# A change to a kernel

A Trainium2 kernel in raw Bass. Each change is traced through the code before it is run; then its result is given, and at the end why.

## The inputs

The reference program's inputs, by name, type and shape:

~~~text
x: float32 [16, 256, 256]
ctx_1024: float32 [16, 77, 256]
L0_attn_w_qkv: float32 [768, 256]
L0_attn_w_out: float32 [256, 256]
L0_attn_b_out: float32 [256]
L0_xattn_Wq: float32 [256, 256]
L0_xattn_bq: float32 [256]
L0_xattn_Wk: float32 [256, 256]
L0_xattn_bk: float32 [256]
L0_xattn_Wv: float32 [256, 256]
L0_xattn_bv: float32 [256]
L0_ffn_ln1_weight: float32 [256]
L0_ffn_ln1_bias: float32 [256]
L0_ffn_ln2_weight: float32 [256]
L0_ffn_ln2_bias: float32 [256]
L0_ffn_qkv_weight: float32 [384, 256]
L0_ffn_proj_weight: float32 [256, 256]
L0_ffn_router_weight: float32 [8, 256]
L0_ffn_moe_w1: float32 [8, 256, 512]
L0_ffn_moe_w2: float32 [8, 512, 256]
~~~

## The kernel

This version passes the check below. Parts that the changes do not touch are left out, as marked.

~~~python
from contextlib import ExitStack
import numpy as np
import concourse.bass as bass
from concourse import mybir
F32 = mybir.dt.float32
F32R = mybir.dt.float32r
BF16 = mybir.dt.bfloat16
I32 = mybir.dt.int32
U32 = mybir.dt.uint32
ALU = mybir.AluOpType
ACT = mybir.ActivationFunctionType
AX = mybir.AxisListType.X
# ... lines 13 to 25 left out
E, F = 8, 512
# ... lines 27 to 34 left out
class Steps:
# ... lines 36 to 47 left out
    def repeat(self, count, per):
        entry = self.base + self.n
        with self.eng.Fori(0, count) as j:
# ... lines 51 to 53 left out
        self.base, self.n = entry + count * per, 0
# ... lines 55 to 72 left out
class Memory:
    def __init__(self, nc, stack, prefix):
        self.nc, self.stack, self.prefix = nc, stack, prefix
    def sb(self, name, shape, dt=F32):
        return self.stack.enter_context(self.nc.sbuf_tensor(f"{self.prefix}_{name}", shape, dt))
    def ps(self, name, shape):
        return self.stack.enter_context(self.nc.psum_tensor(f"{self.prefix}_{name}", shape, F32))
    def sem(self, name):
        return self.stack.enter_context(self.nc.semaphore(f"{self.prefix}_{name}"))
# ... lines 82 to 97 left out
def context_keys(nc, mem_all, dram, const, kept):
# ... lines 99 to 103 left out
    with ExitStack() as stack:
# ... lines 105 to 124 left out
        with nc.Block() as block:
            @block.sync
            def _(sp):
# ... lines 128 to 139 left out
            def _(act):
# ... lines 141 to 161 left out
            def _(dve):
# ... lines 163 to 181 left out
            def _(pe):
# ... lines 183 to 203 left out
def two_attentions(nc, mem_all, dram, const, kept, keep):
    with ExitStack() as stack:
# ... lines 206 to 269 left out
        def plain_repeat(eng):
            def repeat(count):
                with eng.Fori(0, count) as j:
                    yield j
            return repeat
        with nc.Block() as block:
            @block.sync
            def _(sp):
# ... lines 278 to 322 left out
            def _(pool):
# ... lines 324 to 327 left out
                def root(which, turns):
# ... lines 329 to 331 left out
                    nc.gpsimd.tensor_tensor(rstd[which][:, :], var[which][:, :], const["minus_half"][:, 0:T], ALU.pow)\
# ... lines 333 to 337 left out
                def step(k):
# ... lines 339 to 351 left out
                    if old.there:
# ... lines 353 to 365 left out
                        nc.gpsimd.tensor_tensor(x2[old.par][:, :, D], own_var[:, :], const["minus_half"][:, 0:T], ALU.pow)\
# ... lines 367 to 370 left out
            def _(act):
# ... lines 372 to 442 left out
            def _(dve):
# ... lines 444 to 454 left out
                def diagonal(n):
                    dve.wait_ge(sum_mm, n.n + 1)
                    wait(dve, num_mm, n.n)
                    blocks = bcast(const["head_mask"][:, :].unsqueeze(2), [P, 8, HD])
# ... lines 459 to 462 left out
                    for c in range(C):
                        ins = nc.vector.tensor_scalar(kv_sum[:, c, P:], const["head_mask"][:, :], p_sum[:, c, P:P + 1],
# ... lines 465 to 550 left out
                pipeline(step, lambda count: steps.repeat(count, 2 * 19))
            @block.tensor
            def _(pe):
# ... lines 554 to 590 left out
                def turn_att(n):
                    pe.wait_ge(att_ready, n.n + 1)
                    wait(pe, s_ready[0], n.n)
                    for t in range(T):
                        for c in range(C):
                            ins = nc.tensor.transpose(p_att[:, c, t * P:(t + 1) * P], att[:, t, c * P:(c + 1) * P],
                                                      const["identity"][:, :])
# ... lines 598 to 606 left out
                def turn_x1(n):
                    pe.wait_ge(x1_ready, n.n + 1)
                    pe.wait_ge(diag_ready, upto(n.n + 2))
                    for t in range(T):
                        for c in range(C):
                            ins = nc.tensor.transpose(p_x1[:, c, t * P:(t + 1) * P], x1[n.par][:, t, c * P:(c + 1) * P],
                                                      const["identity"][:, :])
# ... lines 614 to 623 left out
                def turn_prob(n):
# ... lines 625 to 627 left out
                    for t in range(T):
                        ins = nc.tensor.transpose(p_p[0:CTX, t * P:(t + 1) * P], prob[:, t, :], const["identity"][:, :])
# ... lines 630 to 673 left out
                pipeline(step, plain_repeat(pe))
class Banks:
    def __init__(self, m, name, banks, order):
        self.banks = banks
        self.full = [m.sem(f"{name}_full{i}") for i in range(len(banks))]
        self.free = [m.sem(f"{name}_free{i}") for i in range(len(banks))]
        self.order = {what: n for n, what in enumerate(order)}
        assert len(self.order) == len(order)
    def turn(self, *what):
        n = self.order[what]
        return n % len(self.banks), n // len(self.banks)
    def fill(self, pe, *what):
        bank, turn = self.turn(*what)
        wait(pe, self.free[bank], turn)
        return self.banks[bank], self.full[bank]
    def wait_full(self, eng, *what):
        bank, turn = self.turn(*what)
        eng.wait_ge(self.full[bank], turn + 1)
    def read(self, eng, *what):
        self.wait_full(eng, *what)
        bank, _ = self.turn(*what)
        return self.banks[bank], self.free[bank]
    def wait_read(self, eng, *what):
        bank, turn = self.turn(*what)
        eng.wait_ge(self.free[bank], turn + 1)
class Region:
    def __init__(self, nc, start, kbytes):
        self.nc, self.start, self.end = nc, start, start + kbytes * 1024
    def place(self, name, kbyte, shape, dt=F32):
        offset = self.start + int(kbyte * 1024)
        assert offset + 4 * int(np.prod(shape[1:])) <= self.end
        return self.nc.alloc_sbuf_tensor_at(f"region_{name}", shape, dt, offset=offset)
def part(words, at, *dims):
    size = int(np.prod(dims))
    names = [f"d{i}" for i in range(len(dims))]
    return words[:, at:at + size].rearrange(f"p ({' '.join(names)}) -> p {' '.join(names)}", **dict(zip(names, dims)))
class ExpertWeights:
    def __init__(self, nc, m, keep, w1_hi, w2_hi):
        self.nc, self.keep = nc, keep
        self.high = {"w1": w1_hi, "w2": w2_hi}
        self.low = {n: keep[n][:, :, :].bitcast(F32R) for n in ("w1", "w2")}
        self.per = {"w1": C, "w2": K4}
        self.high_made = {n: m.sem(f"{n}_high") for n in ("w1", "w2")}
        self.split = {n: m.sem(f"{n}_split") for n in ("w1", "w2")}
    def make_high(self, name, e):
        rows = slice(e * self.per[name], (e + 1) * self.per[name])
        self.nc.scalar.activation(self.high[name][:, rows, :], self.keep[name][:, rows, :], ACT.Copy).then_inc(self.high_made[name], 1)
    def make_low(self, dve, name, e):
        dve.wait_ge(self.high_made[name], e + 1)
        rows = slice(e * self.per[name], (e + 1) * self.per[name])
        self.nc.vector.tensor_tensor(self.low[name][:, rows, :], self.keep[name][:, rows, :],
                                     self.high[name][:, rows, :].bitcast(F32), ALU.subtract).then_inc(self.split[name], 1)
def second_half(nc, dram, const, keep):
    with ExitStack() as stack:
        m = Memory(nc, stack, "half")
        place = Region(nc, REGION_START, REGION_KB).place
        keep["place"] = place
        keep["banks"] = [m.ps(f"bank{i}", [P, 512]) for i in range(8)]
        weights = ExpertWeights(nc, m, keep, place("w1_hi", 0, [P, E * C, F], F32R), place("w2_hi", 32, [P, E * K4, D], F32R))
        early = range(E - 1)
        attention = batch_axis_attention(nc, Memory(nc, stack, "ba"), dram, const, keep, weights, early)
        moe = experts(nc, Memory(nc, stack, "ex"), dram, const, keep, weights)
        assert nc.sbuf_base <= REGION_START
        with nc.Block() as block:
            @block.sync
            def _(sp):
                moe["sync"](sp)
            @block.gpsimd
            def _(pool):
                attention["gpsimd"](pool)
                moe["gpsimd"](pool)
            @block.scalar
            def _(act):
                attention["scalar"](act)
                moe["scalar"](act)
            @block.vector
            def _(dve):
                attention["vector"](dve)
                moe["vector"](dve)
            @block.tensor
# ... lines 754 to 759 stand in the diff
            nc.gpsimd.indirect_dma_start(
                out=dram["dispatched"], out_offset=bass.IndirectOffsetOnAxis(ap=keep["slot_u"][g % SENDS][:, u, k:k + 1], axis=0),
                in_=keep["xh2"][g % SENDS][:, u, :], in_offset=None).then_inc(keep["scattered"][g % SENDS], 16)
def batch_axis_attention(nc, m, dram, const, keep, weights, early):
    BLK = P // B
    HALF = P // 2
    w_qkv, w_proj, w_router, ln1_w, ln1_b, ln2_w, ln2_b = (
        keep[n] for n in ("w_qkv2", "w_proj", "w_router", "ln1_w", "ln1_b", "ln2_w", "ln2_b"))
    prefix, ones, ident_b, hidden_keys, own_kv = (const[n] for n in ("prefix", "ones", "ident_b", "hidden_keys", "own_kv"))
    stats_h, mv_h = m.sb("stats_h", [P, NI, 6]), m.sb("mv_h", [P, NI, 2])
    var, mean = m.sb("var", [P, NI]), m.sb("mean", [P, NI])
    rstd_h, shift_h = m.sb("rstd_h", [P, NI]), m.sb("shift_h", [P, NI])
    place = keep["place"]
    xh1 = place("xh1", 28, [P, NI, D])
    xn_t = place("xn_t", 32, [P, C, NI * P])
    q_t = [place(f"q_t{i}", 36 + 4 * i, [P, 2, BLK, REP, B]) for i in range(2)]
    k_diag = [place(f"k_diag{i}", 44 + 4 * i, [P, 2, BLK, KV, B]) for i in range(2)]
    v_turned = place("v_turned", 52, [P, BLK, 2, KV, B])
    v_diag = [place(f"v_diag{i}", 56 + 4 * i, [P, BLK, P]) for i in range(2)]
    prob = [place(f"prob{i}", 64 + 2 * i, [P, 32, B]) for i in range(2)]
    top, total, rec = ([m.sb(f"{n}{i}", [P, 32]) for i in range(2)] for n in ("top", "total", "rec"))
    prob_t = place("prob_t", 68, [P, 2, 4, P])
    o_t = place("o_t", 72, [P, REP, 2, P])
    h_rows = place("h_rows", 76, [P, NI, D])
    xh2_t = place("xh2_t", 80, [P, C, NI, P])
    gelu_sample = m.sb("gelu_sample", [P, E])
    logits = m.sb("logits", [P, NI, E])
    best = m.sb("best", [P, NI, 8])
    best_at = m.sb("best_at", [P, NI, 8], U32)
    shifted = m.sb("shifted", [P, NI, E + 2])
    gate_sum = m.sb("gate_sum", [P, NI])
    gate_rec = m.sb("gate_rec", [P, NI])
    picked = m.sb("picked", [P, NI + 1, E], BF16)
    place = m.sb("place", [P, NI, E])
    masked = m.sb("masked", [P, NI, 2, E])
    hot = m.sb("hot", [P, NI, 2, E])
    slot = m.sb("slot", [P, NI, 2])
    tokens = m.sb("tokens", [P, TILES])
    tail_no = m.sb("tail_no", [P, 2])
    xh2, slot_u, count, experts, segments, one_e, tile_no, tail = (
        keep[n] for n in ("xh2", "slot_u", "count", "experts", "segments", "one_e", "tile_no", "tail"))
    resid, x2_out = keep["resid"], keep["x2_out"]
    def there(g):
        return 0 <= g < GROUPS
    order = []
    for n in range(-2, GROUPS + 1):
        for what, g, parts in (("s", n, 2), ("kv", n + 1, 1), ("q", n + 1, 2), ("p", n, 2), ("x", n + 2, 2), ("o", n, 2),
                               ("v", n + 1, 2), ("a", n, 2), ("h", n - 1, 2)):
            order += [(what, g, i) for i in range(parts) if there(g)]
    bank_of = Banks(m, "bank", keep["banks"][:7], order)
    p_r = keep["banks"][7]
    names = ("pool_const h_var h_rstd xh1_ready k_ready v_turned shift_done exp_done prob_ready "
             "h_ready keep_done xh2_ready logits_mm shifted_ready gates_exp picked_ready place_mm slots_ready "
             "pool_step dve_step").split()
    s = {n: m.sem(n) for n in names}
    keep["keep_done"] = s["keep_done"]
    def gpsimd_program(pool):
        done = s["pool_const"]
        nc.gpsimd.iota(experts[:, :], [[1, E]], base=0, channel_multiplier=0,
                       allow_small_or_imprecise_dtypes=True).then_inc(done, 1)
        nc.gpsimd.iota(segments[:, :], [[SEGMENT, E]], base=0, channel_multiplier=0,
                       allow_small_or_imprecise_dtypes=True).then_inc(done, 1)
        nc.gpsimd.memset(picked[:, NI, :], 0.0).then_inc(done, 1)
        nc.gpsimd.memset(count[:, :], 0.0).then_inc(done, 1)
        nc.gpsimd.memset(one_e[:, :], 1.0).then_inc(done, 1)
        nc.gpsimd.memset(tail[:, :, :], 0.0).then_inc(done, 1)
        nc.gpsimd.iota(tail_no[:, :], [[P, 2]], base=2 * TOKENS, channel_multiplier=1,
                       allow_small_or_imprecise_dtypes=True).then_inc(done, 1)
        nc.gpsimd.iota(tile_no[:, :], [[1, MOE_TILES]], base=0, channel_multiplier=0,
                       allow_small_or_imprecise_dtypes=True).then_inc(done, 1)
        nc.gpsimd.iota(tokens[:, :], [[1, TILES]], base=0, channel_multiplier=TILES,
                       allow_small_or_imprecise_dtypes=True).then_inc(done, 1)
        pool.wait_ge(done, 9)
        nc.gpsimd.memset(tail[:, :, D + 1:D + 3], -1.0).then_inc(done, 1)
        nc.gpsimd.tensor_copy(tail[:, :, D:D + 1], tail_no[:, :].unsqueeze(2)).then_inc(done, 1)
        steps = Steps(pool, s["pool_step"])
        def root(g):
            wait_apart(pool, s["h_var"], g + 1)
            steps.chain(nc.gpsimd.tensor_scalar(var[:, :], mv_h[:, :, 1], EPS, None, ALU.add))
            wait(pool, s["xh2_ready"], g)
            steps.chain(nc.gpsimd.tensor_tensor(rstd_h[:, :], var[:, :], const["minus_half"][:, :], ALU.pow))
# ... lines 841 to 976 left out
    def vector_program(dve):
# ... lines 978 to 982 left out
        def keys(g):
            bank_of.wait_full(dve, "kv", g, 0)
            bank = bank_of.banks[bank_of.turn("kv", g, 0)[0]]
# ... lines 986 to 1034 left out
            steps.need(added[g])
            dve.sem_inc(free, 1)
            dve.sem_inc(s["h_ready"], 1)
        def route_pick(g):
            if g == 0:
                dve.wait_ge(s["pool_const"], 11)
            dve.wait_ge(s["logits_mm"], g + 1)
            steps.need_apart(steps.mark(nc.vector.tensor_copy(logits[:, :, :],
                                                              p_r[:, 0:NI * E].rearrange("p (u e) -> p u e", e=E))))
            for u in range(NI):
                last = steps.mark(nc.vector.max(best[:, u, :], logits[:, u, :]))
            steps.need_apart(last)
            leader = best[:, :, 0:1]
            wait(dve, s["slots_ready"], g)
            steps.mark(nc.vector.tensor_tensor(shifted[:, :, 0:E], logits[:, :, :], bcast(leader, [P, NI, E]),
                                               ALU.subtract))
            steps.need(steps.mark(nc.vector.tensor_tensor(shifted[:, :, E:E + 2], best[:, :, 0:2],
                                                          bcast(leader, [P, NI, 2]), ALU.subtract)))
            dve.sem_inc(s["shifted_ready"], 1)
            for u in range(NI):
                last = steps.mark(nc.vector.max_index(best_at[:, u, :], best[:, u, :], logits[:, u, :]))
            steps.need(last)
            rows = xh2[g % SENDS]
            chosen = rows[:, :, D + 1:D + 3]
            steps.mark(nc.vector.tensor_copy(rows[:, :, D:D + 1], tokens[:, g * NI:(g + 1) * NI].unsqueeze(2)))
            steps.chain(nc.vector.tensor_copy(chosen, best_at[:, :, 0:2]))
            for k in range(2):
                last = steps.mark(nc.vector.tensor_tensor(hot[:, :, k, :], bcast(chosen[:, :, k:k + 1], [P, NI, E]),
                                                          bcast(experts[:, :].unsqueeze(1), [P, NI, E]), ALU.is_equal))
            steps.need(last)
            nc.vector.tensor_tensor(picked[:, 0:NI, :], hot[:, :, 0, :], hot[:, :, 1, :], ALU.add)\
                .then_inc(s["picked_ready"], 1)
        def route_slots(g):
            dve.wait_ge(s["gates_exp"], g + 1)
            steps.chain(nc.vector.tensor_reduce(gate_sum[:, :], shifted[:, :, 0:E], AX, ALU.add))
            steps.chain(nc.vector.reciprocal(gate_rec[:, :], gate_sum[:, :]))
            steps.mark(nc.vector.tensor_tensor(xh2[g % SENDS][:, :, D + 3:D + 5], shifted[:, :, E:E + 2],
                                               bcast(gate_rec[:, :].unsqueeze(2), [P, NI, 2]), ALU.mult))
            dve.wait_ge(s["place_mm"], g + 1)
            places = p_r[:, NI * E:(2 * NI + 1) * E].rearrange("p (u e) -> p u e", e=E)
            steps.chain(nc.vector.tensor_tensor(place[:, :, :], places[:, 0:NI, :],
                                                bcast(count[:, :].unsqueeze(1), [P, NI, E]), ALU.add))
            steps.mark(nc.vector.tensor_tensor(count[:, :], places[:, NI, :], count[:, :], ALU.add))
            steps.chain(nc.vector.tensor_tensor(place[:, :, :], place[:, :, :],
                                                bcast(segments[:, :].unsqueeze(1), [P, NI, E]), ALU.add))
            steps.chain(nc.vector.tensor_tensor(masked[:, :, :, :], bcast(place[:, :, :].unsqueeze(2), [P, NI, 2, E]),
                                                hot[:, :, :, :], ALU.mult))
            steps.chain(nc.vector.tensor_reduce(slot[:, :, :], masked[:, :, :, :], AX, ALU.add))
            nc.vector.tensor_copy(slot_u[g % SENDS][:, :, :], slot[:, :, :]).then_inc(s["slots_ready"], 1)
        for e in early:
            weights.make_low(dve, "w1", e)
        for par in range(2):
            dve.wait_ge(x2_out[par], B // 2 * T * 16)
        for n in range(-1, GROUPS):
            if there(n):
                score_top(n, 0)
                score_top(n, 1)
                normalise_prob(n, 0)
                normalise_prob(n, 1)
            if there(n + 1):
                keys(n + 1)
                values(n + 1)
            if there(n - 1):
                second_statistics(n - 1)
            if there(n - 2):
                route_pick(n - 2)
                if n == GROUPS - 1:
                    route_slots(n - 2)
            if there(n):
                add(n, 0)
                add(n, 1)
            if there(n - 2) and n < GROUPS - 1:
                route_slots(n - 2)
        second_statistics(GROUPS - 1)
        route_pick(GROUPS - 2)
        route_slots(GROUPS - 2)
        weights.make_low(dve, "w1", E - 1)
        weights.make_low(dve, "w2", 0)
        route_pick(GROUPS - 1)
        route_slots(GROUPS - 1)
# ... lines 1115 to 1120 stand in the diff
                bank, full = bank_of.fill(pe, what, g, c)
                for u in range(NI):
                    ins = nc.tensor.transpose(bank[:, u * P:(u + 1) * P], rows[:, u, c * P:(c + 1) * P], ident[:, :])
                ins.then_inc(full, 1)
        def project(g):
            for c in range(C):
                bank_of.wait_read(pe, "x", g, c)
            def features(out, which):
                for c in range(C):
                    tiles = xn_t[:, c, :].rearrange("p (y i n) -> p y i n", y=2, i=2)
                    for i in range(2):
                        ins = nc.tensor.matmul(out[HALF * i:HALF * (i + 1), :], w_qkv[:, c, which * HALF:(which + 1) * HALF],
                                               tiles[:, :, i, :], start=(c == 0), stop=(c == C - 1))
                return ins
            bank, full = bank_of.fill(pe, "kv", g, 0)
            features(bank[:, 0:256], REP)
            features(bank[:, 256:512], REP + 1).then_inc(full, 1)
            for j in range(2):
                bank, full = bank_of.fill(pe, "q", g, j)
                features(bank[:, 0:256], 2 * j)
                features(bank[:, 256:512], 2 * j + 1).then_inc(full, 1)
        def scores(g):
            pe.wait_ge(s["k_ready"], g + 1)
            for j in range(2):
                bank_of.wait_read(pe, "q", g, j)
            fills = [bank_of.fill(pe, "s", g, i) for i in range(2)]
            for i, (bank, _) in enumerate(fills):
                nc.tensor.matmul(bank[:, :], ident_b[:, :], hidden_keys[:, :], start=True, stop=False)
            for b2 in range(BLK // 2):
                for ip in range(2):
                    cols = slice((b2 * 2 + ip) * HALF, (b2 * 2 + ip + 1) * HALF)
                    for x in range(2):
                        for i, (bank, full) in enumerate(fills):
                            half = slice(HALF * i, HALF * (i + 1))
                            ins = nc.tensor.matmul(
                                bank[HALF * x:HALF * (x + 1), cols],
                                q_t[g % 2][half, ip, 2 * b2 + x, :, :].rearrange("p r t -> p (r t)"),
                                k_diag[g % 2][half, ip, 2 * b2 + x, :, :].rearrange("p k t -> p (k t)"),
                                start=False, stop=(b2, ip) == (BLK // 2 - 1, 1))
                            if (b2, ip, x) == (BLK // 2 - 1, 1, 1):
                                ins.then_inc(full, 1)
        def turn_prob(g, i):
            pe.wait_ge(s["prob_ready"], 2 * g + i + 1)
            bank, full = bank_of.fill(pe, "p", g, i)
            for b2 in range(4):
                ins = nc.tensor.transpose(bank[:, b2 * P:(b2 + 1) * P],
                                          prob[i][:, b2 * 8:(b2 + 1) * 8, :].rearrange("p n t -> p (n t)"), ident[:, :])
            ins.then_inc(full, 1)
        def turn_values(g):
            pe.wait_ge(s["v_turned"], g + 1)
            for j in range(2):
                bank, full = bank_of.fill(pe, "v", g, j)
                for b in range(4):
                    ins = nc.tensor.transpose(bank[:, b * P:(b + 1) * P],
                                              v_turned[:, 4 * j + b, :, :, :].rearrange("p i k t -> p (i k t)"), ident[:, :])
                ins.then_inc(full, 1)
        def outputs(g):
            for i in range(2):
                bank_of.wait_read(pe, "p", g, i)
                bank_of.wait_read(pe, "v", g, i)
            fills = [bank_of.fill(pe, "o", g, y) for y in range(2)]
            for b in range(BLK):
                for i in range(2):
                    for y, (bank, full) in enumerate(fills):
                        half = slice(HALF * y, HALF * (y + 1))
                        ins = nc.tensor.matmul(bank[HALF * i:HALF * (i + 1), b * HALF:(b + 1) * HALF],
                                               v_diag[g % 2][half, b, HALF * i:HALF * (i + 1)],
                                               prob_t[half, i, b // 2, HALF * (b % 2):HALF * (b % 2 + 1)], start=True, stop=True)
                        if (b, i) == (BLK - 1, 1):
                            ins.then_inc(full, 1)
        def attended(g):
            for y in range(2):
                bank_of.wait_read(pe, "o", g, y)
            fills = [bank_of.fill(pe, "a", g, i) for i in range(2)]
            for y in range(2):
                for r in range(REP):
                    for i, (bank, full) in enumerate(fills):
                        half = slice(HALF * i, HALF * (i + 1))
                        ins = nc.tensor.matmul(bank[:, y * D:(y + 1) * D], o_t[half, r, y, :], w_proj[half, r, :],
                                               start=(r == 0), stop=(r == REP - 1))
                        if (y, r) == (1, REP - 1):
                            ins.then_inc(full, 1)
        def route(g):
# ... lines 1204 to 1206 left out
            for u in range(NI):
                for c in range(C):
                    ins = nc.tensor.matmul(p_r[:, u * E:(u + 1) * E], xh2_t[:, c, u, :], w_router[:, c, :],
                                           start=(c == 0), stop=(c == C - 1))
            ins.then_inc(s["logits_mm"], 1)
        def count_places(g):
            pe.wait_ge(s["picked_ready"], g + 1)
            places = p_r[:, NI * E:(2 * NI + 1) * E]
# ... lines 1215 to 1250 left out
def experts(nc, m, dram, const, keep, weights):
    count, experts, segments, one_e, tile_no = (keep[n] for n in ("count", "experts", "segments", "one_e", "tile_no"))
    n_tiles, up_to, before = m.sb("n_tiles", [P, E]), m.sb("up_to", [P, E]), m.sb("before", [P, E])
# ... lines 1254 to 1274 left out
    banks = keep["banks"]
    p_x = banks[0][:, 0:C * P].rearrange("p (c n) -> p c n", n=P)
    p_h, p_y = banks[1:3], banks[5:7]
    p_t = [bank[:, 0:K4 // 2 * P].rearrange("p (c n) -> p c n", n=P) for bank in banks[3:5]]
    names = ("table_ready token_ready tails_ready tails_out x_mm x_ready x_high x_split h_mm "
# ... lines 1280 to 1307 left out
    def end_pool(pool):
        for j, (first, wide) in enumerate(TURNS):
# ... lines 1310 to 1316 left out
            nc.gpsimd.tensor_tensor(en_rstd[par][:, 0:wide], en_var[par][:, 0:wide], const["minus_half"][:, 0:wide], ALU.pow)\
# ... lines 1318 to 1361 left out
    def plain_repeat(eng):
        def repeat(count):
            with eng.Fori(0, count) as j:
                yield j
        return repeat
    def sync_program(sp):
        sp.wait_ge(s["tails_ready"], 1)
        with sp.Fori(0, E) as e:
            row = sp.value_load(tail_i[0:1, bass.ds(e, 1)], min_val=0, max_val=E * SEGMENT - 2 * P)
            sp.dma_start(dram["dispatched"][bass.ds(row, 2 * P), :].rearrange("(t p) d -> p t d", p=P),
                         keep["tail"][:, :, :]).then_inc(s["tails_out"], 16)
        sp.wait_ge(s["tails_out"], 16 * E)
# ... lines 1374 to 1434 left out
    def vector_program(dve):
        V = nc.vector
        steps = Steps(dve, s["dve_step"])
        def tile_table():
            steps.chain(V.tensor_scalar(count_i[:, :], count[:, :], float(P - 1), None, ALU.add))
# ... lines 1440 to 1443 left out
            steps.chain(V.tensor_tensor(tail_row[:, :], count[:, :], segments[:, :], ALU.add))
# ... lines 1445 to 1498 left out
        def first(turn, t, par):
            for i in range(2):
                copy_token(0, i)
                split_x(i, i)
            for e in range(E // 2, E):
                weights.make_low(dve, "w2", e)
            gates_and_homes(0, 0)
            gates_and_homes(1, 1)
            copy_token(1, 0)
            split_hidden(t, par)
            split_x(t + 2, par)
        def step(turn, t, par, more=True):
            y_gated(turn if par else turn - 1, t - 1, 1 - par)
            gates_and_homes(t + 1, 1 - par)
            if more:
                copy_token(turn + 1, par)
            split_hidden(t, par)
            if more:
                split_x(t + 2, par)
        def end(turn, t, par):
            y_gated(turn if par else turn - 1, t - 1, 1 - par)
            split_hidden(t, par)
            y_gated(turn, t, par)
        moe_pipeline(first, step, end, lambda count: steps.repeat(count, 2 * 4))
        end_vector(dve, steps)
    def tensor_program(pe):
        def turn_x(turn, t, par):
            pe.wait_ge(xm_in[par], turn * 16 + 16)
            wait(pe, s["x_ready"], t)
            for c in range(C):
                ins = nc.tensor.transpose(p_x[:, c, :], xm[par][:, c * P:(c + 1) * P], const["identity"][:, :])
            ins.then_inc(s["x_mm"], 1)
        def pairs(hi, lo, w_hi, w_lo, per, expert):
            own_hi, own_lo = (w[:, bass.ds(expert * per, per), :] for w in (w_hi, w_lo))
            return [((hi[:, c, :], lo[:, c, :]), (own_hi[:, c, :], own_lo[:, c, :])) for c in range(per)]
        def up(t, par, expert):
            pe.wait_ge(s["x_split"], t + 1)
            wait(pe, s["hid_ready"], t - 1)
            split_products(nc, p_h[par][:, :], pairs(x_hi[par], x_lo[par], w1_hi, w1_lo, C, expert))\
                .then_inc(s["h_mm"], 1)
        def turn_hidden(t, par):
            pe.wait_ge(s["hid_ready"], t + 1)
            wait(pe, s["hid_split"], 2 * t)
            for half in range(2):
                for c in range(K4 // 2):
                    cols = slice((half * K4 // 2 + c) * P, (half * K4 // 2 + c + 1) * P)
                    ins = nc.tensor.transpose(p_t[half][:, c, :], hid[par][:, cols], const["identity"][:, :])
                ins.then_inc(s["t_mm"], 1)
        def down(t, par, expert):
            wait(pe, s["y_ready"], t - 1)
            parts = pairs(hid_hi[par], hid_lo[par], w2_hi, w2_lo, K4, expert)
            for half, cs in enumerate(HALVES):
                pe.wait_ge(s["hid_split"], 2 * t + half + 1)
                ins = split_products(nc, p_y[par][:, 0:D], parts[cs], start=(half == 0), stop=(half == 1))
            ins.then_inc(s["y_mm"], 1)
        expert_reg = [pe.alloc_register(f"expert{i}") for i in range(2)]
        def read_expert(t, par):
            pe.reg_load(expert_reg[par], expert_i[0:1, bass.ds(t, 1)])
        def expert_of(par):
            return pe.snap(expert_reg[par], min_val=0, max_val=E - 1)
        def first(turn, t, par):
            turn_x(0, 0, 0)
            turn_x(0, 1, 1)
            read_expert(0, 0)
            read_expert(1, 1)
            pe.wait_ge(weights.split["w1"], E)
            up(0, 0, expert_of(0))
            turn_hidden(0, 0)
            turn_x(1, 2, 0)
            up(1, 1, expert_of(1))
            pe.wait_ge(weights.split["w2"], E)
        def step(turn, t, par, more=True):
            down(t - 1, 1 - par, expert_of(1 - par))
            read_expert(t + 1, 1 - par)
            turn_hidden(t, par)
            if more:
                turn_x(turn + 1, t + 2, par)
            up(t + 1, 1 - par, expert_of(1 - par))
        def end(turn, t, par):
            down(t - 1, 1 - par, expert_of(1 - par))
# ... lines 1579 to 1584 stand in the diff
    const = {
        "identity": m.sb("identity", [P, P]),
        "head_mask": m.sb("head_mask", [P, 8]),
        "minus_half": m.sb("minus_half", [P, NI]),
        "prefix": m.sb("prefix", [P, P], BF16),
        "ones": m.sb("ones", [P, P], BF16),
        "ident_b": m.sb("ident_b", [P, P], BF16),
        "hidden_keys": m.sb("hidden_keys", [P, 512], BF16),
        "own_kv": m.sb("own_kv", [P, KV]),
    }
    row_i, row_f, col_f, limit = m.sb("row_i", [P, 1], I32), m.sb("row_f", [P, 1]), m.sb("col_f", [P, B]), m.sb("limit", [P, B])
    identity, head_mask, prefix = const["identity"], const["head_mask"], const["prefix"]
    step, dve_step = m.sem("const_step"), m.sem("const_dve_step")
    with nc.Block() as block:
        @block.gpsimd
        def _(pool):
            nc.gpsimd.memset(identity[:, :], 0.0).then_inc(step, 1)
            nc.gpsimd.memset(head_mask[:, :], 1.0).then_inc(step, 1)
            nc.gpsimd.memset(const["minus_half"][:, :], -0.5).then_inc(step, 1)
            nc.gpsimd.memset(prefix[:, :], 1.0).then_inc(step, 1)
            nc.gpsimd.memset(const["ones"][:, :], 1.0).then_inc(step, 1)
            nc.gpsimd.iota(row_i[:, :], [[0, 1]], base=0, channel_multiplier=1).then_inc(step, 1)
            nc.gpsimd.iota(col_f[:, :], [[1, B]], base=0, channel_multiplier=0,
                           allow_small_or_imprecise_dtypes=True).then_inc(step, 1)
            pool.wait_ge(step, 7)
            nc.gpsimd.affine_select(out=identity[:, :], in_=identity[:, :], compare_op=ALU.not_equal,
                                    fill=1.0, base=0, pattern=[[-1, P]], channel_multiplier=1).then_inc(step, 1)
            nc.gpsimd.affine_select(out=head_mask[:, :], in_=head_mask[:, :], compare_op=ALU.is_ge,
                                    fill=0.0, base=0, pattern=[[-HD, 8]], channel_multiplier=1).then_inc(step, 1)
            nc.gpsimd.affine_select(out=prefix[:, :], in_=prefix[:, :], compare_op=ALU.is_gt, fill=0.0, base=0,
                                    pattern=[[1, P]], channel_multiplier=-1).then_inc(step, 1)
            pool.wait_ge(step, 10)
            nc.gpsimd.affine_select(out=head_mask[:, :], in_=head_mask[:, :], compare_op=ALU.is_ge,
                                    fill=0.0, base=HD - 1, pattern=[[HD, 8]], channel_multiplier=-1).then_inc(step, 1)
            pool.wait_ge(step, 11)
        @block.vector
        def _(dve):
            steps = Steps(dve, dve_step)
            dve.wait_ge(step, 11)
            steps.chain(nc.vector.tensor_scalar(row_i[:, :], row_i[:, :], B - 1, None, ALU.bitwise_and))
            steps.chain(nc.vector.tensor_copy(row_f[:, :], row_i[:, :]))
            steps.chain(nc.vector.tensor_scalar(limit[:, :], col_f[:, :], row_f[:, 0:1], None, ALU.is_le))
            steps.chain(nc.vector.tensor_scalar(limit[:, :], limit[:, :], -1.0, -LOW, ALU.add, ALU.mult))
            steps.mark(nc.vector.tensor_copy(const["hidden_keys"][:, :].rearrange("p (n t) -> p n t", t=B),
                                             bcast(limit[:, :].unsqueeze(1), [P, 32, B])))
            steps.mark(nc.vector.tensor_copy(const["ident_b"][:, :], identity[:, :]))
            steps.chain(nc.vector.tensor_tensor(const["own_kv"][:, :], head_mask[:, 0:KV], head_mask[:, KV:2 * KV], ALU.add))
    return const
def decoder_kernel(nc, dram):
    with ExitStack() as stack:
        m = Memory(nc, stack, "all")
        def scratch(name, shape):
            return nc.dram_tensor(name, shape, F32, kind="Internal").ap()
        rows = "(t p) d -> p t d"
        dram = dict(dram)
        dram["x_rows"] = dram["x"].rearrange(rows, p=P)
        dram["moe_w1_rows"] = dram["moe_w1"].rearrange("p e c f -> p (e c) f")
        dram["moe_w2_rows"] = dram["moe_w2"].rearrange("p e k h -> p (e k) h")
        dram["dispatched"] = scratch("dispatched", [E * SEGMENT, ROW])
        dram["results"] = scratch("results", [2 * TOKENS + 2 * P, D])
        dram["results_of"] = [dram["results"][k * TOKENS:(k + 1) * TOKENS, :].rearrange("(p i) d -> p i d", p=P)
                              for k in range(2)]
        dram["out_group"] = dram["out"].rearrange("(t b i) d -> b t i d", t=B, b=P // B)
        const = constants(nc, m, dram)
        keep = {"resid": m.sb("resid", [P, TILES, D + 1]), "x2_out": [m.sem(f"x2_out{i}") for i in range(2)],
                "w1": m.sb("w1", [P, E * C, F]), "w2": m.sb("w2", [P, E * K4, D]), "experts_in": m.sem("experts_in"),
                "w_qkv2": m.sb("w_qkv2", [P, C, (REP + 2) * KV * HD]),
                "w_proj": m.sb("w_proj", [P, REP, D]), "w_router": m.sb("w_router", [P, C, E]), "weights_in": m.sem("weights_in")}
        keep |= {name: m.sb(name, [P, C]) for name in ("ln1_w", "ln1_b", "ln2_w", "ln2_b")}
        with ExitStack() as attention_stack:
            n = Memory(nc, attention_stack, "shared")
            kept = {"w_qkv_hi": n.sb("w_qkv_hi", [P, C, 3 * D], F32R), "w_qkv_lo": n.sb("w_qkv_lo", [P, C, 3 * D], F32R),
                    "w_out_hi": n.sb("w_out_hi", [P, C, D], F32R), "w_out_lo": n.sb("w_out_lo", [P, C, D], F32R),
                    "w_v": n.sb("w_v", [P, C, D]),
                    "x_t": [n.sb(f"x_t{i}", [P, C, N]) for i in range(2)], "x_t_in": [n.sem(f"x_t_in{i}") for i in range(2)],
                    "b_out": n.sb("b_out", [P, D]), "b_v": n.sb("b_v", [P, D]), "qk": n.sb("qk", [P, C, B * CTX]),
                    "k_bias": n.sb("k_bias", [P, B * CTX]), "weights_in": n.sem("weights_in")}
            context_keys(nc, m, dram, const, kept)
            two_attentions(nc, m, dram, const, kept, keep)
        keep |= {
            "xh2": [m.sb(f"xh2{i}", [P, NI, ROW]) for i in range(SENDS)],
            "slot_u": [m.sb(f"slot_u{i}", [P, NI, 2], U32) for i in range(SENDS)],
            "count": m.sb("count", [P, E]),
# ... lines 1668 to 1674 left out
        second_half(nc, dram, const, keep)
def kernel(x, ctx_1024, L0_attn_w_qkv, L0_attn_w_out, L0_attn_b_out, L0_xattn_Wq, L0_xattn_bq, L0_xattn_Wk, L0_xattn_bk,
# ... lines 1677 to 1718 left out
    dram["out"] = nc.dram_tensor("out_0_dram", (TOKENS, D), F32, kind="ExternalOutput").ap()
# ... lines 1720 to 1722 left out
~~~

## The check

Each version is built for the chip and then run in the instruction-level simulator with its race detector on. The run must end, and the outputs must be finite and agree with the reference within bounds. A version can fail by a data race, a semaphore race, a deadlock, NaN or inf, wrong values, a read of memory that it has not written, or a refusal by the build. The simulator fills memory that was never written with NaN and refuses most reads of bytes that still belong to an earlier tile.

## Change 1, to the kernel above

~~~diff
--- before.py
+++ after.py
@@ -754,6 +754,9 @@
             def _(pe):
                 attention["tensor"](pe)
                 moe["tensor"](pe)
+def keep_clock(nc, const, bank, count):
+    for _ in range(count):
+        nc.tensor.matmul(bank[:, :], const["ident_b"][:, :], const["hidden_keys"][:, :], start=True, stop=True)
 def send_rows(nc, dram, keep, g, tiles):
     for u in tiles:
         for k in range(2):
@@ -1115,6 +1118,7 @@
     def tensor_program(pe):
         ident = const["identity"]
         pe.wait_ge(keep["weights_in"], 128)
+        keep_clock(nc, const, p_r, 22)
         def turn_rows(g, what, ready, rows):
             pe.wait_ge(ready, g + 1)
             for c in range(C):
@@ -1579,6 +1583,8 @@
             turn_hidden(t, par)
             down(t, par, expert_of(par))
         pe.wait_ge(s["table_ready"], 1)
+        pe.wait_ge(s["tails_out"], 16 * E)
+        keep_clock(nc, const, keep["banks"][7], 9)
         moe_pipeline(first, step, end, plain_repeat(pe))
     return {"sync": sync_program, "gpsimd": gpsimd_program, "scalar": scalar_program, "vector": vector_program, "tensor": tensor_program}
 def constants(nc, m, dram):
~~~

### Trace

1. Hunks in order.
   - Hunk 1 defines `keep_clock(nc, const, bank, count)`: `count` matmuls into `bank[:, :]` ([P, 512] F32) from `ident_b` and `hidden_keys`, start and stop both True, no increment.
   - Hunk 2 calls it in the attention's PE program after `pe.wait_ge(keep["weights_in"], 128)`: 22 matmuls into `p_r`, which is `keep["banks"][7]`.
   - Hunk 3, in the experts' PE program after the `table_ready` wait, adds a wait for `tails_out` at 16 * E = 128 and 9 matmuls into `keep["banks"][7]`.

2. Are the operands legal? `ident_b` is [P, P] BF16 and `hidden_keys` is [P, 512] BF16, both in SBUF. The output is 512 fp32 = 2048 bytes, exactly one bank by the Trainium skill's PSUM page. All 128 contraction rows match. `const` is a parameter of both enclosing functions, `E` is the module's 8, and `"tails_out"` is in the printed `names`. Names and shapes close.

3. Who writes the two constants before the first read? In `constants`, `hidden_keys` and `ident_b` are written by `steps.mark(...)` copies on the vector engine. A `steps.chain(...)` for `own_kv` follows them in the same counted sequence. That block ends, and the blocks of `context_keys` and `two_attentions` run before `second_half`. No printed line writes either tensor again. The read finds finished data: `hidden_keys` holds finite numbers (0 or a multiple of LOW).

4. Can the 22 early matmuls meet an access to bank 7 left from the previous block? The banks are allocated anew after `two_attentions` gave its PSUM back. In the new block the pool engine writes `experts`, `count` and `tail` with no wait in front; `count` is allocated after `attention_stack` closed. So a block boundary has to order all engines, independently of this change. The Block's implementation is not printed, so a small doubt stays there.

5. Who touches bank 7 inside the attention? `Banks` takes `keep["banks"][:7]`, banks 0 to 6. Bank 7 is read by vector in `route_pick` after `dve.wait_ge(s["logits_mm"], g + 1)`, and in `route_slots` after `place_mm`. For g = 0 the increment of `logits_mm` sits on the last matmul of `route(0)`, issued after all 22. The Trainium skill's TensorE page says MATMULs start and complete in program order, so that increment also covers the 22. No bank conflict there.

6. Do the 22 leave accumulation state behind? They set the written-bits of all 512 columns. `route` starts each group with `start=(c == 0)`, which clears bits over the bank and quadrants and overwrites. Each u's group finishes before the next begins, so a later clear harms no open sum. The flags of the matmuls in `count_places` are left out; a start there overwrites, and without one they already follow a clear by `route` in the same bank. Either way the result equals that without the 22.

7. Could the 9 late matmuls overwrite places still to be read? The last reads are in `route_slots(GROUPS - 1)`: `place` from `places[:, 0:NI, :]` by `steps.chain`, then `count` from `places[:, NI, :]` by `steps.mark`, followed by further chains. Vector then runs `tile_table`, whose first instruction reads `count`, and `tail_row` is built from `count`. Sync waits `tails_ready` and loads `tail_i`, and only then issues the DMAs whose completions make 128. The increments of `tails_ready` and `table_ready` are left out, but valid tail rows need `count`, hence both bank reads. The PE wait inherits that order.

8. Can 128 be reached, and by one set of increments only? Sync's `Fori(0, E)` issues 8 DMAs of 16 each: 16, 32, ..., 128. The target is the full total, so a partial DMA count cannot satisfy it. Sync itself waits for the same value, and no printed line clears the semaphore.

9. Could that wait close a cycle? Sync's first wait is `tails_ready`; its producer lies in an omitted line. Its data comes from the tile table, for which PE already waited on `table_ready`, and the DMAs wait on nothing from experts' matmuls. PE's attention work is all issued earlier. No cycle appears.

10. Later use of bank 7: experts name `banks[0]`, `[1:3]`, `[3:5]` and `[5:7]`; bank 7 is free. The 9 results are never read.

11. Forecast: a pass. The riskiest access is the late write into bank 7 against `route_slots(GROUPS - 1)`, closed by `pe.wait_ge(s["tails_out"], 16 * E)` behind the chain through `count`. The remaining doubt is the omitted lines around `tails_ready`.

Verdict before the run: it passes the check (chance of passing: 92 in 100).

### Result

The version passed the check. It also gave the right result on a Trainium2 chip.

## Why change 1 passed

A near version failed with a semaphore race:

~~~text
SemaphoreRace: PE (I-6753) waits for semaphore $217 ex_tails_out >= 96, which can be met by SP (I-2584) (incremented it to 16), SP (I-2584) (incremented it to 32), SP (I-2584) (incremented it to 48), SP (I-2584) (incremented it to 64), SP (I-2584) (incremented it to 80), SP (I-2584) (incremented it to 96) and also by SP (I-2584) (incremented it to 48), SP (I-2584) (incremented it to 64), SP (I-2584) (incremented it to 80), SP (I-2584) (incremented it to 96), SP (I-2584) (incremented it to 112), SP (I-2584) (incremented it to 128): on hardware the wait may pass after either.
~~~

From that version to this one:

~~~diff
--- before.py
+++ after.py
@@ -1584,6 +1584,6 @@
             down(t, par, expert_of(par))
         pe.wait_ge(s["table_ready"], 1)
-        pe.wait_ge(s["tails_out"], 16 * (E - 2))
-        keep_clock(nc, const, keep["banks"][7], 20)
+        pe.wait_ge(s["tails_out"], 16 * E)
+        keep_clock(nc, const, keep["banks"][7], 9)
         moe_pipeline(first, step, end, plain_repeat(pe))
     return {"sync": sync_program, "gpsimd": gpsimd_program, "scalar": scalar_program, "vector": vector_program, "tensor": tensor_program}
~~~

The easiest place to break is the new wait on `tails_out`. Sync issues one tail DMA per expert, `.then_inc(s["tails_out"], 16)`, eight in all, with no wait between them inside the `Fori`. The total is 16 * 8 = 128. `pe.wait_ge(s["tails_out"], 16 * E)` asks for that whole total, so every increment of every DMA is needed and only one set can meet it.

The near version waited for `16 * (E - 2)`, which is 96, or six DMAs' worth out of eight. The message lists one set that climbs 16 to 96 and another that ends 48 to 128: different DMAs can supply the count. The DMA page of the Trainium skill gives the chip's side: DMAs complete out of issue order and their engines' increments mix, so an intermediate value names no finished transfer.

The 9 matmuls then write bank 7. Its printed vector reads, through `places[:, NI, :]` into `count`, come before `tile_table`, which reads `count`; experts name only banks 0 to 6. The 22 early matmuls precede `route` on the PE, whose `start=(c == 0)` overwrites what they leave.

The trace in hindsight. The forecast was right, and step 8 decided it: eight increments of 16 make 128, the full total, so no subset suffices. The near version's 96 confirms that reasoning. Steps 4, 6, 7 and 9 rested partly on left-out lines: the Block's boundary, the flags in `count_places`, and the producers of `tails_ready` and `table_ready`. The pass leaves no simulator fault at those doors, and the chip run gave the right result; the lines themselves remain unseen. Step 5's use of program order for MATMULs agrees with the TensorE page.

To carry over. When a wait is added on a semaphore that several DMAs in flight share, issued with no wait between them, add up all their increments and check that the wait asks for the full total; any smaller target can be met by different DMAs.
